# A change to a kernel

A Trainium2 kernel in raw Bass for eight cores. Each change is traced through the code before it is run; then its result is given, and at the end why.

## The inputs

From the reference program:

~~~python
kernel_name = 'mk_vit_tower_d1_tok_img768_r4_cf57db'
~~~

The reference program's inputs, by name, type and shape, before any split over the cores:

~~~text
x: float32 [32, 96, 96, 3]
L0_tok_W: float32 [768, 192]
L0_tok_b: float32 [192]
L0_tok_emb_table: float32 [38, 192]
L0_attn_w_qkv: float32 [576, 192]
L0_attn_w_proj: float32 [192, 192]
L0_attn_b_proj: float32 [192]
L0_ffn_ln1_g: float32 [192]
L0_ffn_ln1_b: float32 [192]
L0_ffn_in_proj_w: float32 [576, 192]
L0_ffn_in_proj_b: float32 [576]
L0_ffn_out_proj_w: float32 [192, 192]
L0_ffn_out_proj_b: float32 [192]
L0_ffn_ln2_g: float32 [192]
L0_ffn_ln2_b: float32 [192]
L0_ffn_router_w: float32 [8, 192]
L0_ffn_router_b: float32 [8]
L0_ffn_w1: float32 [8, 192, 768]
L0_ffn_b1: float32 [8, 768]
L0_ffn_w2: float32 [8, 768, 192]
L0_ffn_b2: float32 [8, 192]
~~~

## The kernel

This version passes the check below. Parts that the changes do not touch are left out, as marked.

~~~python
from contextlib import ExitStack
import numpy as np
import concourse.bass as bass
from concourse import mybir
F32 = mybir.dt.float32
ALU = mybir.AluOpType
ACT = mybir.ActivationFunctionType
AX = mybir.AxisListType
CORES, IMAGES, GRID, PATCH, D = 8, 32, 6, 16, 192
OWN = IMAGES // CORES
OTHERS = IMAGES - OWN
NPATCH = GRID * GRID
TOK = NPATCH + 1
S = TOK + 1
PADS = 64 - TOK
PD = PATCH * PATCH * 3
PC = PD // 128
PIECES = 3
KB = D // 2
OT = 2
PER = OWN // OT
OR = PER * S
XT = 8
XR = OTHERS * NPATCH // XT
TILES = OT + XT
TILE_ROWS = [OR] * OT + [XR] * XT
OWN_COLS = OWN * S
TR = PER * TOK
MC = OWN * TOK
COLS = OWN_COLS + OTHERS * NPATCH
H, DH = 12, 16
HU = 3
NU = H // HU
NG = NU // 2
R = HU * S
UW = 64
UNITS = IMAGES * NU
ITERS = 6
NP = H // 2
HG = H // 4
HP = 128
ALPHA = float(min(np.roots([1.0, 7.0, 15.0, 13.0]).real))
BETA = 7.0 + ALPHA
SHIFT = 13.0 / ALPHA / BETA
STEP = 0.25 * ALPHA * BETA
GROUPS = 4
E, DFF = 8, 768
FC = DFF // 128
EU = E * FC
RING = 12
H_BANKS = 6
FIRST_BLOCK = 8
BLOCKS = [range(0, FIRST_BLOCK)] + [range(j, min(j + H_BANKS, EU)) for j in range(FIRST_BLOCK, EU, H_BANKS)]
KC = D // 64
OUT_ROWS = [slice(0, 32), slice(32, TOK)]
def hidden_bank(j):
    return j % 4 if j < FIRST_BLOCK else (j - FIRST_BLOCK) % H_BANKS
SPREAD = 3
WARM_UP = 7
PE_LEAD = 109
FILL = {(0, 3): 3, (1, 3): 2, (0, 9): 7, (1, 9): 2, (0, 10): 2, (1, 12): 3}
GELU_FILL = 6
LATE = [(0, 11), (1, 11), (1, 12)]
EPS = 1e-5
SCALE = DH ** -0.5
ROOT = float(np.float32(np.sqrt(PADS)))
BIG = 3.0e38
CHUNK_TILES = 2
CHUNK_IMAGES = CHUNK_TILES * XR // NPATCH
CHUNKS = [(0, OWN, 0, OT)] + [(OWN + i * CHUNK_IMAGES, CHUNK_IMAGES, OT + i * CHUNK_TILES, CHUNK_TILES)
                              for i in range(XT // CHUNK_TILES)]
HALVES = 2
KEY_IMAGES = OWN + 2 * CHUNK_IMAGES
def key_image(img):
    return img if img < OWN else OWN + (img - OWN) % (2 * CHUNK_IMAGES)
HALF_ROWS = [slice(0, 64), slice(64, 128)]
BATCHES = [(0, OWN, g, 0) for g in range(NG)]
for chunk in range(1, len(CHUNKS)):
    first = CHUNKS[chunk][0]
    for i, n in ((0, OWN), (OWN, CHUNK_IMAGES - OWN)):
        BATCHES += [(first + i, n, g, chunk) for g in range(NG)]
def last_batch(chunk):
    return max(b for b, batch in enumerate(BATCHES) if batch[3] == chunk)
BATCH_UNITS = [n * HALVES for _, n, _, _ in BATCHES]
UNIT0 = [sum(BATCH_UNITS[:b]) for b in range(len(BATCHES))]
OWN_UNITS = OWN * NU
PAIRS = len(BATCHES) // NG
SUM_ROWS = 64 + HU * PAIRS
SUM_COLS = max(BATCH_UNITS) * S
C_ID = 0
C_SHIFT = C_ID + 128
C_W = C_SHIFT + S
C_HEAD = C_W + 1
C_ONE = C_HEAD + HU
C_HALF = C_ONE + 128
C_STACK = C_HALF + 1
C_SEL = C_STACK + 64
C_COLS = C_SEL + 64 + HU * (PAIRS - 1)
def build(nc, pat_own, pat_oth, w_tok, pos, b_tok, consts, wqk1, wv1, wproj1, bproj1, wqk2, bq2, bk2, wv2, bv2,
          wproj2, bproj2, affine, affine2, router, b_router, w1, w2, b1, b2, pick, out):
    with ExitStack() as ctx:
        embedding = ExitStack()
        scoring = ExitStack()
        def sb(name, shape, stack=ctx):
            return stack.enter_context(nc.sbuf_tensor(f"{name}_sb", shape, F32))
        def sem(name):
            return ctx.enter_context(nc.semaphore(name))
        def sems(name, n):
            return [sem(f"{name}{i}") for i in range(n)]
# ... lines 110 to 116 left out
        X = [sb(f"x_{s}", [128, NP, S]) for s in range(OWN)]
        V = [sb(f"v_{s}", [128, NP, S]) for s in range(OWN)]
        W = [sb(f"w_{s}", [128, NP, S]) for s in range(OWN)]
        gall = [sb(f"gall_{s}", [128, NP, S]) for s in range(OWN)]
        at = sb("at", [64 + S, OWN, H, S])
        ht = sb("ht", [128, RING, MC])
# ... lines 123 to 206 left out
        vs = sb("vs", [64 + S, OT, D])
        ubd = sb("ubd", [128, OWN, NP, 2 * DH])
        red = sb("red", [R, 2])
        diag, fin = sb("diag", [R, 2, R]), sb("fin", [128, 3])
        cinv = sb("cinv", [128, 1])
        idle = sb("idle", [128, 256])
        warm = sb("warm", [1, 1])
        ps = ctx.enter_context(nc.psum_tensor("ps", [128, 8, 512], F32))
# ... lines 215 to 217 left out
        u_bank = [sc_bank[0], sc_bank[1], qk_bank[0], cs_bank]
        inv_bank = [bank[0], bank[1], bank[4], qk_bank[1]]
        spread_max = bank[4][:, 256:512]
        chain_bank = [bank[0:4], bank[4:8]]
        def at2_bank(t, s):
            return chain_bank[t][(0, 3)[s % PER]]
        pair_bank = [ps[:, 2:4, :], ps[:, 6:8, :]]
        spread_bank = [bank[2], bank[5], bank[6]]
        h_bank, y_bank, out_bank = [bank[i] for i in (0, 1, 3, 4, 2, 5)], bank[7], [bank[4], bank[0]]
        tok_in, consts_in, pos_in = sems("tok_in", PIECES), sem("consts_in"), sems("pos_in", 2)
        patches_in = sems("patches_in", OT + XT)
        qk1_in, attn1_in, attn2_in, moe_in, w1_in, w2_in = (sem("qk1_in"), sem("attn1_in"), sem("attn2_in"), sem("moe_in"),
                                                           sem("w1_in"), sem("w2_in"))
        out_done = sem("out_done")
        idle_ready = sem("idle_ready")
        pos_ready, zeroed, zeroed2, cls_done = sems("pos_ready", 2), sem("zeroed"), sem("zeroed2"), sem("cls_done")
        dve_step = sem("dve_step")
        var2_done, veps2_done, rstd2_done = sems("var2_done", OT), sems("veps2_done", OT), sems("rstd2_done", OT)
        vepsu_done, rstdu_done = sems("vepsu_done", OT), sems("rstdu_done", OT)
        var_done, veps_done, rstd_done = sem("var_done"), sem("veps_done"), sem("rstd_done")
        emb_ps, h_done, xn_done, xt_ps, xt_sb = sem("emb_ps"), sem("h_done"), sem("xn_done"), sem("xt_ps"), sem("xt_sb")
        qk_ps, qk_sb = sem("qk_ps"), sem("qk_sb")
        sc_ps, sub_done, exp_done, rz_done, en_done, cs_ps = (sem("sc_ps"), sem("sub_done"), sem("exp_done"), sem("rz_done"),
                                                              sem("en_done"), sem("cs_ps"))
        an_done, at_ps, at_sb, gram_ps, gram_sb = sem("an_done"), sem("at_ps"), sem("at_sb"), sem("gram_ps"), sem("gram_sb")
        v_ps, v_sb, u_ps, u_sb = sem("v_ps"), sem("v_sb"), sem("u_ps"), sem("u_sb")
        diag_done, spread_ps, cinv_done = sem("diag_done"), sem("spread_ps"), sem("cinv_done")
        x_done, x_seen, half_ps, r_done, vw_done = (sems("x_done", OWN), sems("x_seen", OWN), sems("half_ps", OWN),
                                                    sems("r_done", OWN), sems("vw_done", OWN))
        zeroed3 = sem("zeroed3")
        bias_ps, bias_sb = sem("bias_ps"), sem("bias_sb")
        nt_ps, nt_sb, proj_ps = sem("nt_ps"), sem("nt_sb"), sem("proj_ps")
        hown_b, h2_done, u_done, ub_done, xn2_done = sem("hown_b"), sem("h2_done"), sem("u_done"), sem("ub_done"), sem("xn2_done")
        x2_ps, x2_sb, qk2_ps, qk2_sb0, qk2_sb1 = sem("x2_ps"), sem("x2_sb"), sem("qk2_ps"), sem("qk2_sb0"), sem("qk2_sb1")
        v2_ps, v2_sb = sems("v2_ps", OT), sem("v2_sb")
        sc2_ps, sub2_done, exp2_done, an2_done = sem("sc2_ps"), sem("sub2_done"), sem("exp2_done"), sem("an2_done")
        at2_ps, at2_sb, ot_ps, ot_sb, mix_ps = (sem("at2_ps"), sems("at2_sb", PER), sem("ot_ps"),
                                                          sem("ot_sb"), sem("mix_ps"))
        xp_done, xm_n, xm_ps, xm_sb, router_ps, lsh_done, pe8_done = (sem("xp_done"), sem("xm_n"), sem("xm_ps"), sem("xm_sb"),
                                                                      sem("router_ps"), sem("lsh_done"), sem("pe8_done"))
        cmb_done, cmbt_ps, cmbt_sb, cb_ps, cb_sb0, cb_sb1 = (sem("cmb_done"), sem("cmbt_ps"), sem("cmbt_sb"), sem("cb_ps"),
                                                             sem("cb_sb0"), sem("cb_sb1"))
        h_ps, gelu_done, hc_done, down_done, yt_sb, yo_ps, outs_done = (
            sem("h_ps"), sem("gelu_done"), sem("hc_done"), sem("down_done"), sems("yt_sb", OT), sem("yo_ps"),
            sem("outs_done"))
        hacc_done = sem("hacc_done")
        cmbt_zero, warm_done, v2_end, yt_zero = sem("cmbt_zero"), sem("warm_done"), sem("v2_end"), sem("yt_zero")
        block = ctx.enter_context(nc.Block())
        GROUP_PIECES = HALVES + HU
        QK_PIECES = NG * GROUP_PIECES
        class Steps:
            def __init__(self, eng, sem_):
                self.eng, self.sem, self.n = eng, sem_, 0
            def done(self, ins):
                self.n += 1
                ins.then_inc(self.sem, 1)
            def wait(self):
                self.eng.wait_ge(self.sem, self.n)
        def tokens(ap):
            return ap.rearrange("p (s n) -> p s n", n=S)[:, :, 0:TOK]
        def token_cols(t):
            return slice(t * TR, (t + 1) * TR)
        def cols(i):
            return slice(i * OR, (i + 1) * OR) if i < OT else slice(OWN_COLS + (i - OT) * XR, OWN_COLS + (i - OT + 1) * XR)
        def wide(ap, n):
            return ap.unsqueeze(2).to_broadcast([ap.shape[0], ap.shape[1], n])
        def pairs(b):
            return b[0:HP, 0:NP * S].rearrange("p (a n) -> p a n", n=S)
        def images_of(t):
            return range(t * PER, (t + 1) * PER)
        def unit_view(b, n, w=S):
            return b[0:R, 0:n * w].rearrange("p (a n) -> p a n", n=w)
        PE_ORDER = ("E0 E1 E2 T0 W4 E3 T1 Q0 T2 E4 T3 S0 Q1 E5 S1 T4 E6 S2 T5 M0 Q2 M1 E7 S3 T6 E8 S4 T7 M2 "
                    "Q3 M3 E9 S5 T8 S6 T9 M4 Q4 C0 B14 C1 C2 A0 B15 B16 B17 A1 M5 V0 V1 G0 G1 M6 G2 M7 M8 G3").split()
        DVE_ORDER = ("F0 F1 B0 F2 B1 F3 B2 B3 F4 S0 S1 B4 N0 N1 F5 S2 S3 B5 N2 N3 F6 S4 S5 B6 N4 N5 F7 S6 S7 B7 N6 N7 F8 S8 S9 "
                     "B8 N8 N9 F9 S10 S11 B9 N10 S12 S13 N11 A0 N12 N13 S14 S15 S16 S17 N14 N15 N16 N17").split()
        ACT_ORDER = ("T0 T1 Q0 T2 T3 X0 X1 Q1 T4 X2 X3 T5 X4 X5 Q2 T6 X6 X7 T7 X8 X9 Q3 T8 X10 X11 T9 X12 X13 Q4 X14 A0 "
                     "X15 A1 X16 X17 V0 G0 G1 G2 G3").split()
        POOL_ORDER = "R2 R3 R4 C0 N0 N1 R5 N2 N3 R6 N4 N5 R7 N6 N7 R8 N8 N9 R9 N10 N11 N12 N13 H0 H1 N14 N15 N16 N17".split()
        SEQUENCE = [("I", t, k) for k in range(2 * ITERS) for t in range(OT)]
        SEQUENCE += [("C", 0, 0), ("C", 0, 1), ("C", 1, 0), ("C", 1, 1)]
        for k in range(2, 11):
            SEQUENCE += [("C", 0, k), ("C", 1, k)]
        def spread_copy(copy, i):
            n = min(SPREAD, E - i * SPREAD)
            return copy(cb[:, i * SPREAD:i * SPREAD + n, :],
                        spread_bank[i][:, 0:n * MC].rearrange("p (e n) -> p e n", e=n))
        def out_features(copy, t):
            return copy(yt[:, :, t * OR:(t + 1) * OR].rearrange("p c (s n) -> p c s n", n=S)[:, :, :, 0:TOK],
                        y_bank[:, 0:KC * MC].rearrange("p (c s n) -> p c s n", c=KC, n=TOK)[:, :, t * PER:(t + 1) * PER, :])
        def run_sequence(inverse, chain):
            for kind, t, k in SEQUENCE:
                if kind == "I":
                    inverse(t, k)
                else:
                    chain(t, k)
        def run_experts(units, down, chain):
            for n, block_units in enumerate(BLOCKS):
                units(block_units)
                if n == 0:
                    for t, k in LATE:
                        chain(t, k)
                elif down:
                    down(BLOCKS[n - 1])
            if down:
                down(BLOCKS[-1])
        def run(order, steps):
            for step in order:
                steps[step[0]](int(step[1:]))
        @block.sync
        def _(sp):
# ... lines 329 to 357 left out
            for e in range(E):
                sp.dma_start(w1t[:, e, :, :, :], w1[e]).then_inc(w1_in, 16)
            sp.wait_ge(cs_ps, len(BATCHES))
            for e in range(E):
                if e == 0:
                    for s in range(OWN):
                        sp.wait_ge(half_ps[s], 2 * ITERS)
                elif e % 2 == 0:
                    sp.wait_ge((h2_done, x2_ps, sc2_ps)[e // 2 - 1], OT)
                sp.dma_start(w2t[:, e, :], w2[e]).then_inc(w2_in, 16)
            for t in range(OT):
                sp.wait_ge(outs_done, t + 1)
                for rows in OUT_ROWS:
                    sp.dma_start(out[t * PER, rows, :], outs[rows, t, :]).then_inc(out_done, 16)
            sp.wait_ge(out_done, 16 * OWN * len(OUT_ROWS))
        QK1_IN, ATTN1_IN, ATTN2_IN, MOE_IN = 16 * 2, 16 * 4, 16 * 10, 16 * 6
        @block.tensor
        def _(pe):
            mm = nc.tensor.matmul
            def tr(dst, src, n):
                return nc.tensor.transpose(dst, src, ident[0:n, 0:n])
            def keep_busy(free_bank, n):
                for _ in range(n):
                    mm(free_bank[:, 0:128], idle[:, 0:128], idle[:, 0:128], start=True, stop=True)
            def fill(free_bank, n):
                for _ in range(n):
                    mm(free_bank[:, 0:256], idle[:, 0:128], idle[:, 0:256], start=True, stop=True)
            def clear(b):
                mm(b[:, 0:NP * S], idle[:, 0:128], idle[:, 0:NP * S], start=True, stop=True)
            for _ in range(PE_LEAD):
                pe.nop(nofuse=True)
            pe.wait_ge(idle_ready, 1)
            for b in at_bank:
                fill(b[:, NP * S:], 1)
            def embed(i):
                if i > 0:
                    pe.wait_ge(patches_in[i], 16)
                if i >= 2:
                    pe.wait_ge(h_done, i - 1)
                m = TILE_ROWS[i]
                for k in range(PC):
                    if i == 0 and k % (PC // PIECES) == 0:
                        pe.wait_ge(tok_in[k // (PC // PIECES)], 32)
                    src = pt_own[:, i, k, :] if i < OT else pt_oth[:, i - OT, k, :]
                    last = mm(emb_bank[i % 2][0:m, 0:D], src, wtok[:, k, :], start=(k == 0), stop=(k == PC - 1))
                last.then_inc(emb_ps, 1)
            def turn(i):
                if i == 0:
                    pe.wait_ge(consts_in, 16)
                pe.wait_ge(xn_done, i + 1)
                if i >= 1:
                    pe.wait_ge(xt_sb, i)
                m = TILE_ROWS[i]
                tr(tr_bank[0:KB, 0:m], xn[0:m, i % 2, 0:KB], m)
                tr(tr_bank[0:KB, 128:128 + m], xn[0:m, i % 2, KB:D], m).then_inc(xt_ps, 1)
            def qk(chunk):
                first, n, t0, nt_ = CHUNKS[chunk]
                cs = slice(cols(t0).start, cols(t0 + nt_ - 1).stop)
                width = cs.stop - cs.start
                if chunk == 0:
                    pe.wait_ge(qk1_in, QK1_IN)
                pe.wait_ge(xt_sb, t0 + nt_)
                for g in range(NG):
                    if chunk >= 1:
                        pe.wait_ge(qk_sb, (chunk - 1) * QK_PIECES + (g + 1) * GROUP_PIECES)
                    for kind in range(2):
                        dst = qk_bank[g][:, kind * width:(kind + 1) * width]
                        mm(dst, wqk[0][0][:, 2 * g + kind, :], xt[:, 0, cs], start=True, stop=False)
                        last = mm(dst, wqk[0][1][:, 2 * g + kind, :], xt[:, 1, cs], start=False, stop=True)
                    last.then_inc(qk_ps, 1)
            def batch_scores(b):
                g = b % NG
                img, n, _, chunk = BATCHES[b]
                pe.wait_ge(qk_sb, QK_PIECES * chunk + GROUP_PIECES * (g + 1))
                if b == 2:
                    pe.wait_ge(cls_done, 2 * NG)
                if b >= 2:
                    pe.wait_ge(sub_done, b - 1)
                for i in range(n):
                    c = i * HALVES * S
                    last = mm(sc_bank[g][0:R, c:c + HALVES * S], qm[:, g, img + i, :, :].rearrange("p h n -> p (h n)"),
                              kt[:, g, key_image(img + i), :, :].rearrange("p k n -> p (k n)"), start=True, stop=True)
                last.then_inc(sc_ps, 1)
            def scores(pair):
                for g in range(NG):
                    batch_scores(NG * pair + g)
            def sums(pair):
                pe.wait_ge(en_done, NG * (pair + 1))
                for g, rows in enumerate(HALF_ROWS):
                    b = NG * pair + g
                    n = BATCH_UNITS[b]
                    mm(cs_bank[rows, 0:n * S], sel[pair], ex[:, UNIT0[b]:UNIT0[b] + n, :].rearrange("p u n -> p (u n)"),
                       start=(pair == 0), stop=(pair == PAIRS - 1)).then_inc(cs_ps, 1)
            def clear_inverse(s):
                if s == 0:
                    pe.wait_ge(h_done, TILES)
                if s == 2:
                    pe.wait_ge(xt_sb, TILES)
                if s == 3:
                    pe.wait_ge(qk_sb, QK_PIECES * len(CHUNKS))
                clear(inv_bank[s])
            def own_rows(s):
                return slice(s % PER * 64, s % PER * 64 + S)
            def own_at(pair):
                pe.wait_ge(an_done, 2)
                for t in range(NU):
                    for s in range(pair * PER, (pair + 1) * PER):
                        last = mm(at_bank[pair][own_rows(s), t * R:(t + 1) * R], an[:, s, t, :], ident[0:R, 0:R],
                                  start=True, stop=True)
                last.then_inc(at_ps, 1)
            def own_v(pair):
                if pair == 0:
                    pe.wait_ge(attn1_in, ATTN1_IN)
                    pe.wait_ge(qk_sb, QK_PIECES * (len(CHUNKS) - 1) + GROUP_PIECES)
                for k in range(2):
                    for s in range(pair * PER, (pair + 1) * PER):
                        last = mm(qk_bank[0][own_rows(s), pair * D:(pair + 1) * D], xt[:, k, s * S:(s + 1) * S], wv[0][k][:, :],
                                  start=(k == 0), stop=(k == 1))
                last.then_inc(v_ps, 1)
            def own_gram(s):
                pe.wait_ge(at_sb, 1 if s == 0 else OT)
                if s >= 2:
                    pe.wait_ge(gram_sb, s - 1)
                for h in range(H):
                    p, rows = h // 2, slice(h % 2 * 64, h % 2 * 64 + S)
                    last = mm(emb_bank[s % 2][rows, p * S:(p + 1) * S], at[own_rows(s), s // PER, h, :],
                              at[own_rows(s), s // PER, h, :], start=True, stop=True)
                last.then_inc(gram_ps, 1)
            def own_u(s):
                if s < 2:
                    pe.wait_ge(sub_done, len(BATCHES) - 1 + s)
                if s == 0:
                    pe.wait_ge(v_sb, 1)
                for h in range(H):
                    p, rows = h // 2, slice(h % 2 * 64, h % 2 * 64 + S)
                    last = mm(u_bank[s][rows, p * DH:(p + 1) * DH], at[own_rows(s), s // PER, h, :], vs[own_rows(s), s // PER, h * DH:(h + 1) * DH],
                              start=True, stop=True)
                last.then_inc(u_ps, 1)
            run(PE_ORDER, {"W": lambda n: fill(cs_bank, n), "E": embed, "T": turn, "Q": qk, "S": scores, "M": sums, "A": own_at, "G": own_gram, "V": own_v,
                           "C": clear_inverse, "B": batch_scores})
            pe.wait_ge(sub_done, len(BATCHES))
            fill(sc_bank[1], 1)
            pe.wait_ge(diag_done, 2)
            mm(spread_max[:, 0:2 * R], ones[0:R, :], diag[:, :, :].rearrange("p a n -> p (a n)"), start=True, stop=True)\
                .then_inc(spread_ps, 1)
            for s in range(PER):
                own_u(s)
            clear_inverse(OWN - 1)
            def taken(sem_, n):
                pe.wait_ge(sem_, n)
                pe.sem_inc(sem_, -n)
            def products(s, left, right, seen=None):
                for h in range(H):
                    p, half, rows = h // 2, HALF_ROWS[h % 2], slice(h % 2 * 64, h % 2 * 64 + S)
                    last = mm(inv_bank[s][rows, p * S:(p + 1) * S], left[half, p, :], right[half, p, :], start=True, stop=True)
                    if h == 0 and seen:
                        last.then_inc(seen, 1)
                last.then_inc(half_ps[s], 1)
            def square(s):
                taken(x_done[s], 1)
                products(s, X[s], X[s], x_seen[s])
            def multiply(s):
                taken(vw_done[s], 2)
                products(s, V[s], W[s])
            def project(src, l, t, dst):
                n = (NG, HG)[l]
                for g in range(n):
                    last = mm(dst, src[:, t, g, :], wproj[l][:, g, :], start=(g == 0), stop=(g == n - 1))
                return last
            def features(t, dst):
                tr(dst[0:KB, 0:OR], xn2[:, t, 0:KB], OR)
                return tr(dst[0:KB, OR:2 * OR], xn2[:, t, KB:D], OR)
            def values2(t, i):
                tok = slice((t * PER + i) * S, (t * PER + i + 1) * S)
                dst = chain_bank[t][1][0:S, i * D:(i + 1) * D]
                mm(dst, x2[0][:, tok], wv[1][0][:, :], start=True, stop=False)
                mm(dst, x2[1][:, tok], wv[1][1][:, :], start=False, stop=True).then_inc(v2_ps[t], 1)
            def chain(t, k):
                C = chain_bank[t]
                tok = slice(t * OR, (t + 1) * OR)
                images = range(t * PER, (t + 1) * PER)
                if k == 0:
# ... lines 540 to 542 left out
                    for s in images:
                        for p in range(NP):
                            g, j = p // 3, p % 3
                            c = g * OR + s % PER * S
                            last = mm(C[0][j * 32:(j + 1) * 32, c:c + S], ubd[0:64 + S, s, p, :], X[s][0:64 + S, p, :], start=True, stop=True)
                    last.then_inc(nt_ps, 1)
                    if t == 0:
# ... lines 550 to 554 left out
                if k == 1 and t == 1:
                    pe.wait_ge(attn2_in, ATTN2_IN)
                    for g in range(HG):
                        last = mm(C[2][0:OR, 0:D], bv[:, g, :], wproj[1][:, g, :], start=(g == 0), stop=(g == HG - 1))
                    last.then_inc(bias_ps, 1)
                if k == 3:
                    pe.wait_ge(xn2_done, t + 1)
                    features(t, C[0]).then_inc(x2_ps, 1)
                if k == 4:
# ... lines 564 to 566 left out
                    for g in range(NG):
                        if t == 1 and g == 0:
                            pe.wait_ge(bias_sb, 1)
                        for kind in range(2):
                            dst = C[2 + g][:, kind * OR:(kind + 1) * OR]
                            mm(dst, wqk[1][0][:, 2 * g + kind, :], x2[0][:, tok], start=True, stop=False)
                            last = mm(dst, wqk[1][1][:, 2 * g + kind, :], x2[1][:, tok], start=False, stop=True)
                        last.then_inc(qk2_ps, 1)
                if k == 5:
                    for g, ready in enumerate((qk2_sb0, qk2_sb1)):
# ... lines 577 to 579 left out
                        for s in images:
                            c = s % PER * HALVES * S
                            last = mm(C[2 + g][0:R, c:c + HALVES * S], qm2[:, g, s, :, :].rearrange("p h n -> p (h n)"),
                                      kt2[:, g, s, :, :].rearrange("p k n -> p (k n)"), start=True, stop=True)
                    last.then_inc(sc2_ps, 1)
                    if t == OT - 1:
# ... lines 586 to 593 left out
                if k == 7:
# ... lines 595 to 599 left out
                    for s in images:
                        for h in range(H):
                            c = h // 4 * OR + s % PER * S
                            last = mm(C[2][h % 4 * 32:(h % 4 + 1) * 32, c:c + S], v2[0:TOK, s, h * DH:h * DH + 32], at[0:TOK, s, h, :],
                                      start=True, stop=True)
                    last.then_inc(ot_ps, 1)
                if k == 8:
# ... lines 607 to 613 left out
                if k == 10:
# ... lines 615 to 617 left out
                    for c in range(KC):
                        last = mm(C[2][0:TR, 0:E], xm[0:64, c, token_cols(t)], wr[:, c, :], start=(c == 0), stop=(c == KC - 1))
                    last.then_inc(router_ps, 1)
                if k == 11:
                    pe.wait_ge(cmb_done, t + 1)
                    tr(C[2][0:E, 0:TR], cmb[0:TR, t, :], TR).then_inc(cmbt_ps, 1)
                if k == 12:
                    pe.wait_ge(cmbt_sb, OT)
                    for e in range(E):
                        i = e % SPREAD * MC
                        last = mm(spread_bank[e // SPREAD][:, i:i + MC], pickt[:, e, :], cmbt[:, :], start=True, stop=True)
                        if e % SPREAD == SPREAD - 1 or e == E - 1:
                            last.then_inc(cb_ps, 1)
            def hidden(units):
                for j in range(units.start, units.stop, 2):
# ... lines 633 to 640 left out
                    elif j >= 4:
                        pe.wait_ge(gelu_done, j + 2 - (4 if j < FIRST_BLOCK + 4 else H_BANKS))
                    for c in range(KC):
                        for i, rows in enumerate(HALF_ROWS):
                            last = mm(h_bank[hidden_bank(j + i)][:, 0:MC], w1t[rows, e, f // 2, c, :], xm[rows, c, :],
                                      start=(c == 0), stop=(c == KC - 1))
                            if c == KC - 1:
                                last.then_inc(h_ps, 1)
            def down(units):
                if units.start == 0:
                    pe.wait_ge(w2_in, 16 * E)
                    for c in range(KC):
                        mm(y_bank[0:64, c * MC:(c + 1) * MC], b2t[:, c * 64:(c + 1) * 64], cmbt[:, :],
                           start=(c == 0), stop=False)
                for j in range(units.start, units.stop, 2):
                    pe.wait_ge(hc_done, j + 2)
                    for c in range(KC):
                        for i, rows in enumerate(HALF_ROWS):
                            e, f = (j + i) // FC, (j + i) % FC
                            last = mm(y_bank[rows, c * MC:(c + 1) * MC], w2t[:, e, f * D + c * 64:f * D + (c + 1) * 64],
                                      ht[:, (j + i) % RING, :], start=(j == 0 and i == 1 and c == 0), stop=(j + 2 == EU and c == KC - 1))
                            if c == KC - 1:
# ... lines 663 to 668 left out
            def busy_chain(t, k):
                keep_busy(y_bank if k > 9 else bank[3], FILL.get((t, k), 0))
                chain(t, k)
            run_sequence(lambda t, k: None, busy_chain)
            run_experts(hidden, down, busy_chain)
            for t in range(OT):
                pe.wait_ge(yt_sb[t], 1)
                tok = slice(t * OR, (t + 1) * OR)
                for c in range(KC):
                    last = mm(out_bank[t][0:OR, c * 64:(c + 1) * 64], yt[:, c, tok], stack, start=True, stop=True)
                last.then_inc(yo_ps, 1)
        @block.scalar
        def _(act):
            def copy(dst, src, scale=1.0):
                return nc.scalar.activation(dst, src, ACT.Copy, scale=scale)
            def turned(i):
                act.wait_ge(xt_ps, i + 1)
                m = TILE_ROWS[i]
                copy(xt[:, :, cols(i)], tr_bank[0:KB, 0:256].rearrange("p (k n) -> p k n", k=2)[:, :, 0:m]).then_inc(xt_sb, 1)
            def qk(chunk):
                first, n, _, _ = CHUNKS[chunk]
                toks = (0, S) if chunk == 0 else (1, TOK)
                width = n * (toks[1] - toks[0])
                if chunk == 0:
# ... lines 693 to 696 left out
                for g in range(NG):
                    act.wait_ge(qk_ps, chunk * NG + g + 1)
                    keys, queries = [qk_bank[g][:, i * width:(i + 1) * width].rearrange("p (b n) -> p b n", b=n) for i in range(2)]
                    for half, rows in enumerate(HALF_ROWS):
                        place = key_image(first)
                        copy(kt[rows, g, place:place + n, half, toks[0]:toks[1]], keys[rows]).then_inc(qk_sb, 1)
                    for h in range(HU):
                        copy(qm[:, g, first:first + n, h, toks[0]:toks[1]], queries, head[h]).then_inc(qk_sb, 1)
            def exp(b):
                act.wait_ge(sub_done, b + 1)
                part = ex[:, UNIT0[b]:UNIT0[b] + BATCH_UNITS[b], :]
                nc.scalar.activation(part, part, ACT.Exp, scale=SCALE).then_inc(exp_done, 1)
            def own_at(pair):
                act.wait_ge(at_ps, pair + 1)
                copy(at[0:64 + S, pair, :, :], at_bank[pair][0:64 + S, 0:H * S].rearrange("p (h n) -> p h n", n=S)).then_inc(at_sb, 1)
            def own_v(_):
                act.wait_ge(v_ps, OT)
                copy(vs[:, :, :], qk_bank[0][0:64 + S, 0:OT * D].rearrange("p (s n) -> p s n", s=OT)).then_inc(v_sb, 1)
            def own_g(s):
                act.wait_ge(gram_ps, s + 1)
                copy(gall[s][0:HP, :, :], pairs(emb_bank[s % 2])).then_inc(gram_sb, 1)
            def own_u(s):
                if s == 0:
                    act.wait_ge(zeroed3, 1)
                act.wait_ge(u_ps, s + 1)
                for h in range(2):
                    rows = slice(h * 64, h * 64 + S)
                    copy(ubd[rows, s, :, h * DH:(h + 1) * DH],
                         u_bank[s][rows, 0:NP * DH].rearrange("p (a n) -> p a n", n=DH)).then_inc(u_sb, 1)
            run(ACT_ORDER, {"T": turned, "Q": qk, "X": exp, "A": own_at, "V": own_v, "G": own_g})
            def inverse(t, k):
                if t == k == 0:
                    act.wait_ge(cinv_done, 1)
                    act.wait_ge(gram_sb, OWN)
                    for s in (1, 3):
                        copy(X[s][0:HP, :, :], gall[s][0:HP, :, :], cinv[0:HP, :]).then_inc(x_done[s], 1)
                    for s in range(PER):
                        own_u(s)
                if k % 2 == 1:
                    for s in images_of(t):
                        act.wait_ge(half_ps[s], k + 1)
                        copy(X[s][0:HP, :, :], pairs(inv_bank[s]), STEP).then_inc(x_done[s], 1)
            def affine_out(dst, src, c, done):
                nc.scalar.activation(dst, src, ACT.Identity, bias=aff[:, c + 1:c + 2], scale=aff[:, c:c + 1]).then_inc(done, 1)
            def chain(t, k):
                C = chain_bank[t]
                tok = slice(t * OR, (t + 1) * OR)
                images = slice(t * PER, (t + 1) * PER)
                if k == 0:
                    act.wait_ge(nt_ps, t + 1)
                    copy(nt[:, t, :, :], C[0][0:KB, 0:NG * OR].rearrange("p (g n) -> p g n", g=NG)).then_inc(nt_sb, 1)
                    if t == 0:
                        own_u(PER)
# ... lines 750 to 769 left out
                if k == 6:
                    if t == 0:
                        for i in range(OT):
                            act.wait_ge(v2_ps[i], PER)
                            copy(v2[:, i * PER:(i + 1) * PER, 0:D],
                                 chain_bank[i][1][0:S, 0:PER * D].rearrange("p (s n) -> p s n", s=PER)).then_inc(v2_sb, 1)
                    act.wait_ge(at2_ps, PER * t + 1)
                    copy(at[0:TOK, t * PER, :, :], at2_bank(t, 0)[0:TOK, 0:H * S].rearrange("p (h n) -> p h n", n=S))\
                        .then_inc(at2_sb[0], 1)
                if k == 7:
                    act.wait_ge(ot_ps, t + 1)
                    copy(ot[:, t, :, :], C[2][:, 0:HG * OR].rearrange("p (g n) -> p g n", g=HG)).then_inc(ot_sb, 1)
                if k == 9:
                    act.wait_ge(xm_ps, t + 1)
# ... lines 784 to 792 left out
                if k == 11:
                    act.wait_ge(cmbt_ps, t + 1)
                    if t == 0:
                        act.wait_ge(cmbt_zero, 1)
                    copy(cmbt[0:E, token_cols(t)], C[2][0:E, 0:TR]).then_inc(cmbt_sb, 1)
                if k == 12:
                    for i in range(0, -(-E // SPREAD), 2):
                        act.wait_ge(cb_ps, i + 1)
                        spread_copy(copy, i).then_inc(cb_sb0, 1)
            def gelu(units):
                for j in units:
                    e, f = j // FC, j % FC
                    act.wait_ge(h_ps, j + 1)
                    if j >= RING:
                        act.wait_ge(down_done, j - RING + 1)
                    nc.scalar.activation(ht[:, j % RING, :], h_bank[hidden_bank(j)][:, 0:MC], ACT.Gelu, bias=b1t[:, e, f:f + 1])\
                        .then_inc(gelu_done, 1)
            run_sequence(inverse, chain)
            nc.scalar.activation(warm[:, :], idle[0:1, 0:1], ACT.Gelu).then_inc(warm_done, 1)
            act.wait_ge(warm_done, 1)
            run_experts(gelu, None, chain)
            act.wait_ge(down_done, EU)
            act.wait_ge(yt_zero, 1)
            for t in range(OT):
                out_features(copy, t).then_inc(yt_sb[t], 1)
            for t in range(OT):
                act.wait_ge(outs_done, t + 1)
# ... lines 820 to 822 left out
        def _(dve):
            VE = nc.vector
            st = Steps(dve, dve_step)
            def front(i):
                m = TILE_ROWS[i]
                pattern = 0 if i < OT else 1 + (i - OT) % 2
                h = hown[:, i, :] if i < OT else hx[:, i % 2, :]
                dve.wait_ge(emb_ps, i + 1)
                if i in (0, OT):
                    dve.wait_ge(pos_ready[i // OT], 1)
                if i >= OT + 2:
                    dve.wait_ge(xn_done, i - 1)
                VE.tensor_tensor(h, emb_bank[i % 2][0:m, 0:D], posb[0:m, pattern, :], ALU.add).then_inc(h_done, 1)
                dve.wait_ge(h_done, i + 1)
                st.done(VE.bn_stats(stats[0:m, i % 2, :], h))
                st.wait()
                VE.bn_aggr(mv[0:m, i % 2, :], stats[0:m, i % 2, :]).then_inc(var_done, 1)
            def back(i):
                m, p = TILE_ROWS[i], i % 2
                h = hown[:, i, :] if i < OT else hx[:, p, :]
                dve.wait_ge(rstd_done, i + 1)
                if i >= 2:
                    dve.wait_ge(xt_ps, i - 1)
                VE.tensor_scalar(xn[0:m, p, :], h, mv[0:m, p, 0:1], rstd[0:m, p:p + 1], ALU.subtract, ALU.mult).then_inc(xn_done, 1)
            def shift(b):
                n, u0 = BATCH_UNITS[b], UNIT0[b]
                src = unit_view(sc_bank[b % 2], n)
                dve.wait_ge(sc_ps, b + 1)
                st.done(VE.tensor_reduce(mx[:, u0:u0 + n], src, axis=AX.X, op=ALU.max))
                st.wait()
                VE.tensor_tensor(ex[:, u0:u0 + n, :], src, wide(mx[:, u0:u0 + n], S), ALU.subtract).then_inc(sub_done, 1)
            def norm(b):
                n, u0 = BATCH_UNITS[b], UNIT0[b]
                us = slice(u0, u0 + n)
                dve.wait_ge(exp_done, b + 1)
                st.done(VE.tensor_reduce(zs[:, us], ex[:, us, :], axis=AX.X, op=ALU.add))
                st.wait()
                st.done(VE.scalar_tensor_tensor(zr[:, us], ex[:, us, S - 1], float(PADS - 1), zs[:, us], ALU.mult, ALU.add))
                st.wait()
                VE.reciprocal(rz[:, us], zr[:, us]).then_inc(rz_done, 1)
                dve.wait_ge(rz_done, b + 1)
                st.done(VE.tensor_tensor(rowsum[:, us], zr[:, us], rz[:, us], ALU.mult))
            def own_a(_):
                dve.wait_ge(consts_in, 16)
                for g in range(NG):
                    dve.wait_ge(en_done, g + 1)
                    units = ex[:, UNIT0[g]:UNIT0[g] + BATCH_UNITS[g], :].rearrange("p (s k) n -> p s k n", k=HALVES)
                    st.done(VE.tensor_scalar(an[:, :, g * HALVES:(g + 1) * HALVES, :], units, wcol, None, ALU.mult))
                st.wait()
                for g in range(NG):
                    pad = an[:, :, g * HALVES:(g + 1) * HALVES, S - 1]
                    VE.tensor_scalar(pad, pad, ROOT, None, ALU.mult).then_inc(an_done, 1)
            def own_u(s):
                dve.wait_ge(zeroed3, 1)
                dve.wait_ge(u_ps, s + 1)
                for h in range(2):
                    rows = slice(h * 64, h * 64 + S)
                    VE.tensor_copy(ubd[rows, s, :, h * DH:(h + 1) * DH],
                                   u_bank[s][rows, 0:NP * DH].rearrange("p (a n) -> p a n", n=DH)).then_inc(u_sb, 1)
            VE.memset(idle[:, :], 0.0).then_inc(idle_ready, 1)
            st.done(VE.memset(red[:, :], 0.0))
            run(DVE_ORDER, {"F": front, "B": back, "S": shift, "N": norm, "A": own_a})
            st.wait()
            st.done(VE.tensor_reduce(red[:, 0:1], rowsum[:, :], axis=AX.X, op=ALU.max))
            st.wait()
            VE.tensor_scalar(diag[:, 0, :], ident[0:R, 0:R], red[:, 0:1], None, ALU.mult).then_inc(diag_done, 1)
            dve.wait_ge(cs_ps, len(BATCHES))
            st.done(VE.tensor_reduce(red[0:SUM_ROWS, 1:2], cs_bank[0:SUM_ROWS, 0:SUM_COLS], axis=AX.X, op=ALU.max))
            st.wait()
# ... lines 892 to 901 left out
            def inverse(t, k):
                n = k // 2
                if t == k == 0:
                    dve.wait_ge(gram_sb, OWN)
                    for s in (0, 2):
                        VE.tensor_scalar(X[s][0:HP, :, :], gall[s][0:HP, :, :], cinv[0:HP, :], None, ALU.mult).then_inc(x_done[s], 1)
                if k % 2 == 0:
                    for s in images_of(t):
                        dve.wait_ge(half_ps[s], k + 1)
                        VE.scalar_tensor_tensor(W[s][0:HP, :, :], pairs(inv_bank[s]), 1.0 / ALPHA, X[s][0:HP, :, :],
                                                ALU.mult, ALU.add).then_inc(vw_done[s], 1)
                        dve.wait_ge(r_done[s], n + 1)
                        VE.scalar_tensor_tensor(V[s][0:HP, :, :], pairs(inv_bank[s]), -1.0 / BETA, V[s][0:HP, :, :],
                                                ALU.mult, ALU.add).then_inc(vw_done[s], 1)
            def moments(t, src, after_, count):
                dve.wait_ge(after_, count)
                st.done(VE.bn_stats(stat2[:, t, :], src))
                st.wait()
                VE.bn_aggr(mv2[:, t, :], stat2[:, t, :]).then_inc(var2_done[t], 1)
            def normalize(t, dst, src, rs, rs_done, nth, done):
                dve.wait_ge(rs_done, nth)
                VE.tensor_scalar(dst, src, mv2[:, t, 0:1], rs[:, t:t + 1], ALU.subtract, ALU.mult).then_inc(done, 1)
            def chain(t, k):
                C = chain_bank[t]
# ... lines 926 to 1010 left out
            def weigh(units):
                if units.start == 0:
                    dve.wait_ge(cb_sb0, 2)
                    dve.wait_ge(cb_sb1, 1)
                for j in units:
                    dve.wait_ge(gelu_done, j + 1)
                    VE.tensor_tensor(ht[:, j % RING, :], ht[:, j % RING, :], cb[:, j // FC, :], ALU.mult).then_inc(hc_done, 1)
# ... lines 1018 to 1026 left out
        def _(pool):
            G = nc.gpsimd
            def inv_sqrt(dst, ve, var, nth, var_done, veps_done, rstd_done, factor=None, eps=EPS):
                pool.wait_ge(var_done, nth)
                if factor:
                    G.tensor_scalar(ve, var, factor, eps, ALU.mult, ALU.add).then_inc(veps_done, 1)
                else:
                    G.tensor_scalar(ve, var, eps, None, ALU.add).then_inc(veps_done, 1)
                pool.wait_ge(veps_done, nth)
                G.tensor_tensor(dst, ve, minus_half[0:dst.shape[0], :], ALU.pow).then_inc(rstd_done, 1)
            def tile(i):
                m, p = TILE_ROWS[i], i % 2
                inv_sqrt(rstd[0:m, p:p + 1], veps[0:m, p:p + 1], mv[0:m, p, 1:2], i + 1, var_done, veps_done, rstd_done)
            def softmax(b):
                us = slice(UNIT0[b], UNIT0[b] + BATCH_UNITS[b])
                pool.wait_ge(rz_done, b + 1)
                G.tensor_tensor(ex[:, us, :], ex[:, us, :], wide(rz[:, us], S), ALU.mult).then_inc(en_done, 1)
            def class_token(_):
                pool.wait_ge(qk_sb, QK_PIECES)
                for g in range(NG):
                    G.tensor_copy(qm[:, g, OWN:, :, 0], qm[:, g, 0, :, 0].unsqueeze(1).to_broadcast([128, OTHERS, HU]))\
                        .then_inc(cls_done, 1)
                    G.tensor_copy(kt[:, g, OWN:, :, 0], kt[:, g, 0, :, 0].unsqueeze(1).to_broadcast([128, KEY_IMAGES - OWN, HALVES])).then_inc(cls_done, 1)
# ... lines 1050 to 1061 left out
            def residual(t):
                if t == 0:
                    pool.wait_ge(attn1_in, ATTN1_IN)
                pool.wait_ge(xn_done, t + 1)
                G.tensor_tensor(hown[:, t, :], hown[:, t, :], bproj[0][:, :], ALU.add).then_inc(hown_b, 1)
            run(POOL_ORDER, {"R": tile, "C": class_token, "N": softmax, "H": residual})
            def inverse(t, k):
                if k % 2 == 0:
                    for s in images_of(t):
                        pool.wait_ge(x_seen[s], k // 2 + 1)
                        G.tensor_tensor(V[s][0:HP, :, :], X[s][0:HP, :, :], shift_eye.unsqueeze(1).to_broadcast([HP, NP, S]), ALU.add)\
                            .then_inc(r_done[s], 1)
            def chain(t, k):
# ... lines 1075 to 1093 left out
def core_images(c):
    return [(c * OWN + i) % IMAGES for i in range(IMAGES)]
def kernel(**inputs):
# ... lines 1097 to 1101 left out
    def by_feature(rows):
        return rows.reshape(rows.shape[0], PC, 128).transpose(2, 1, 0)
# ... lines 1104 to 1116 left out
    consts[:, C_STACK:C_STACK + 64] = np.tile(np.eye(64, dtype=f), (2, 1))
# ... lines 1118 to 1128 left out
    UF = HU * DH
    def qk_columns(w):
        o = np.zeros((w.shape[1], 2 * NG, 128), f)
        for g in range(NG):
            for kind in range(2):
                for half in range(2):
                    r0 = (1 - kind) * D + (2 * g + half) * UF
                    o[:, 2 * g + kind, half * 64:half * 64 + UF] = w[r0:r0 + UF].T
        return o
    def qk_layout(w):
        return qk_columns(w)
    def v_dense(w):
        return w[2 * D:].T
    def proj_dense(w):
        return w.T.reshape(NG, KB, D).transpose(1, 0, 2)
    def by_head(rows):
        o = np.zeros((4, 32, HG, rows.shape[1]), f)
        o[:, 0:DH] = rows.reshape(HG, 4, DH, rows.shape[1]).transpose(1, 2, 0, 3)
        return o.reshape(128, HG, rows.shape[1])
# ... lines 1148 to 1157 left out
    for n, name in enumerate(("g", "b")):
# ... lines 1159 to 1161 left out
        for c in range(KC):
            affine2[:, 2 * c + n] = np.tile(v2[c * 64:(c + 1) * 64], 2)
# ... lines 1164 to 1166 left out
    shared = {
        "w_tok": a["L0_tok_W"].reshape(PC, 128, D).transpose(1, 0, 2), "pos": pos, "b_tok": b_tok, "consts": consts,
        "wqk1": qk_layout(wq), "wv1": v_dense(wq), "wproj1": proj_dense(a["L0_attn_w_proj"]),
        "bproj1": np.tile(a["L0_attn_b_proj"], (OR, 1)),
        "wqk2": qk_layout(wi), "bq2": bq2, "bk2": bk2, "wv2": v_dense(wi),
        "bv2": by_head(np.tile(bi[2 * D:, None], (1, OR))),
        "wproj2": by_head(a["L0_ffn_out_proj_w"].T), "bproj2": np.tile(a["L0_ffn_out_proj_b"], (OR, 1)), "affine": affine,
        "affine2": affine2, "router": a["L0_ffn_router_w"].T.reshape(KC, 64, E).transpose(1, 0, 2), "b_router": np.tile(a["L0_ffn_router_b"], (OR, 1)),
# ... lines 1175 to 1189 left out
    aps = {k: nc.dram_tensor(k, v.shape, F32, kind="ExternalInput").ap() for k, v in in_maps[0].items()}
    out = nc.dram_tensor("out", (OWN, TOK, D), F32, kind="ExternalOutput").ap()
# ... lines 1192 to 1195 left out
~~~

## The check

Each version is built for the chip and then run in the instruction-level simulator with its race detector on. The run must end, and the outputs must be finite and agree with the reference within bounds. A version can fail by a data race, a semaphore race, a deadlock, NaN or inf, wrong values, a read of memory that it has not written, or a refusal by the build. The simulator fills memory that was never written with NaN and refuses most reads of bytes that still belong to an earlier tile.

## Change 1, to the kernel above

~~~diff
--- before.py
+++ after.py
@@ -57,7 +57,7 @@
     return j % 4 if j < FIRST_BLOCK else (j - FIRST_BLOCK) % H_BANKS
 SPREAD = 3
 WARM_UP = 7
-PE_LEAD = 109
+PE_LEAD = 125
 FILL = {(0, 3): 3, (1, 3): 2, (0, 9): 7, (1, 9): 2, (0, 10): 2, (1, 12): 3}
 GELU_FILL = 6
 LATE = [(0, 11), (1, 11), (1, 12)]
@@ -240,6 +240,7 @@
         sc_ps, sub_done, exp_done, rz_done, en_done, cs_ps = (sem("sc_ps"), sem("sub_done"), sem("exp_done"), sem("rz_done"),
                                                               sem("en_done"), sem("cs_ps"))
         an_done, at_ps, at_sb, gram_ps, gram_sb = sem("an_done"), sem("at_ps"), sem("at_sb"), sem("gram_ps"), sem("gram_sb")
+        cleared = sem("cleared")
         v_ps, v_sb, u_ps, u_sb = sem("v_ps"), sem("v_sb"), sem("u_ps"), sem("u_sb")
         diag_done, spread_ps, cinv_done = sem("diag_done"), sem("spread_ps"), sem("cinv_done")
         x_done, x_seen, half_ps, r_done, vw_done = (sems("x_done", OWN), sems("x_seen", OWN), sems("half_ps", OWN),
@@ -288,11 +289,11 @@
         def unit_view(b, n, w=S):
             return b[0:R, 0:n * w].rearrange("p (a n) -> p a n", n=w)
         PE_ORDER = ("E0 E1 E2 T0 W4 E3 T1 Q0 T2 E4 T3 S0 Q1 E5 S1 T4 E6 S2 T5 M0 Q2 M1 E7 S3 T6 E8 S4 T7 M2 "
-                    "Q3 M3 E9 S5 T8 S6 T9 M4 Q4 C0 B14 C1 C2 A0 B15 B16 B17 A1 M5 V0 V1 G0 G1 M6 G2 M7 M8 G3").split()
+                    "Q3 M3 E9 S5 T8 S6 T9 M4 Q4 M5 B14 V0 B15 B16 A0 B17 A1 M6 V1 G0 G1 G2 M7 M8 G3").split()
         DVE_ORDER = ("F0 F1 B0 F2 B1 F3 B2 B3 F4 S0 S1 B4 N0 N1 F5 S2 S3 B5 N2 N3 F6 S4 S5 B6 N4 N5 F7 S6 S7 B7 N6 N7 F8 S8 S9 "
                      "B8 N8 N9 F9 S10 S11 B9 N10 S12 S13 N11 A0 N12 N13 S14 S15 S16 S17 N14 N15 N16 N17").split()
-        ACT_ORDER = ("T0 T1 Q0 T2 T3 X0 X1 Q1 T4 X2 X3 T5 X4 X5 Q2 T6 X6 X7 T7 X8 X9 Q3 T8 X10 X11 T9 X12 X13 Q4 X14 A0 "
-                     "X15 A1 X16 X17 V0 G0 G1 G2 G3").split()
+        ACT_ORDER = ("T0 T1 Q0 T2 T3 X0 X1 Q1 T4 X2 X3 T5 X4 X5 Q2 T6 X6 X7 T7 X8 X9 Q3 T8 X10 X11 T9 Z0 Z1 Z2 X12 X13 Q4 Z3 X14 "
+                     "X15 A0 X16 X17 A1 V0 G0 G1 G2 G3").split()
         POOL_ORDER = "R2 R3 R4 C0 N0 N1 R5 N2 N3 R6 N4 N5 R7 N6 N7 R8 N8 N9 R9 N10 N11 N12 N13 H0 H1 N14 N15 N16 N17".split()
         SEQUENCE = [("I", t, k) for k in range(2 * ITERS) for t in range(OT)]
         SEQUENCE += [("C", 0, 0), ("C", 0, 1), ("C", 1, 0), ("C", 1, 1)]
@@ -382,8 +383,6 @@
             def fill(free_bank, n):
                 for _ in range(n):
                     mm(free_bank[:, 0:256], idle[:, 0:128], idle[:, 0:256], start=True, stop=True)
-            def clear(b):
-                mm(b[:, 0:NP * S], idle[:, 0:128], idle[:, 0:NP * S], start=True, stop=True)
             for _ in range(PE_LEAD):
                 pe.nop(nofuse=True)
             pe.wait_ge(idle_ready, 1)
@@ -448,18 +447,12 @@
                     n = BATCH_UNITS[b]
                     mm(cs_bank[rows, 0:n * S], sel[pair], ex[:, UNIT0[b]:UNIT0[b] + n, :].rearrange("p u n -> p (u n)"),
                        start=(pair == 0), stop=(pair == PAIRS - 1)).then_inc(cs_ps, 1)
-            def clear_inverse(s):
-                if s == 0:
-                    pe.wait_ge(h_done, TILES)
-                if s == 2:
-                    pe.wait_ge(xt_sb, TILES)
-                if s == 3:
-                    pe.wait_ge(qk_sb, QK_PIECES * len(CHUNKS))
-                clear(inv_bank[s])
             def own_rows(s):
                 return slice(s % PER * 64, s % PER * 64 + S)
             def own_at(pair):
                 pe.wait_ge(an_done, 2)
+                if pair == 0:
+                    pe.wait_ge(cleared, OWN - 1)
                 for t in range(NU):
                     for s in range(pair * PER, (pair + 1) * PER):
                         last = mm(at_bank[pair][own_rows(s), t * R:(t + 1) * R], an[:, s, t, :], ident[0:R, 0:R],
@@ -494,7 +487,7 @@
                               start=True, stop=True)
                 last.then_inc(u_ps, 1)
             run(PE_ORDER, {"W": lambda n: fill(cs_bank, n), "E": embed, "T": turn, "Q": qk, "S": scores, "M": sums, "A": own_at, "G": own_gram, "V": own_v,
-                           "C": clear_inverse, "B": batch_scores})
+                           "B": batch_scores})
             pe.wait_ge(sub_done, len(BATCHES))
             fill(sc_bank[1], 1)
             pe.wait_ge(diag_done, 2)
@@ -502,7 +495,7 @@
                 .then_inc(spread_ps, 1)
             for s in range(PER):
                 own_u(s)
-            clear_inverse(OWN - 1)
+            pe.wait_ge(cleared, OWN)
             def taken(sem_, n):
                 pe.wait_ge(sem_, n)
                 pe.sem_inc(sem_, -n)
@@ -723,7 +716,13 @@
                     rows = slice(h * 64, h * 64 + S)
                     copy(ubd[rows, s, :, h * DH:(h + 1) * DH],
                          u_bank[s][rows, 0:NP * DH].rearrange("p (a n) -> p a n", n=DH)).then_inc(u_sb, 1)
-            run(ACT_ORDER, {"T": turned, "Q": qk, "X": exp, "A": own_at, "V": own_v, "G": own_g})
+            def clear(s):
+                if s < 2:
+                    act.wait_ge(h_done, TILES)
+                else:
+                    act.wait_ge(*((xt_sb, TILES) if s == 2 else (qk_sb, QK_PIECES * len(CHUNKS))))
+                copy(inv_bank[s][32:64, 0:NP * S], idle[32:64, 0:NP * S]).then_inc(cleared, 1)
+            run(ACT_ORDER, {"Z": clear, "T": turned, "Q": qk, "X": exp, "A": own_at, "V": own_v, "G": own_g})
             def inverse(t, k):
                 if t == k == 0:
                     act.wait_ge(cinv_done, 1)
~~~

### Trace

1. The diff, in order.
 - `PE_LEAD` 109 to 125: more nops on the PE queue.
 - New semaphore `cleared`.
 - `PE_ORDER`: C0, C1 and C2 go, M5 moves ahead of B14, and V0, A0, M6 and V1 move.
 - `ACT_ORDER`: Z0 to Z3 are added, and A0 and A1 move later.
 - PE `clear` and `clear_inverse` go, and with them the waits on `h_done`, `xt_sb` and `qk_sb`.
 - `own_at(0)` gains a wait `cleared >= 3`.
 - The final `clear_inverse(OWN - 1)` becomes a wait `cleared >= 4`.
 - ACT gains `clear(s)`, a copy of `idle[32:64, 0:228]` into `inv_bank[s][32:64, 0:228]`.

2. Constants: TOK = 37, S = 38, NP = 6, NP*S = 228, H*S = 456, OR = 76, XR = 28*36/8 = 126, TILES = 10, HP = 128. QK_PIECES = 2*5 = 10, five chunks, so the last `qk_sb` value is 50. The PE nops touch no memory, and `pe.wait_ge(idle_ready, 1)` still follows them.

3. Operand legality of the new copy. The source is SBUF fp32, zeroed by `VE.memset(idle[:, :], 0.0)`. The destination is PSUM fp32, which ScalarE may write. The copy starts at partition 32 and covers 32 of them. ACT has no direct wait on `idle_ready`. However, `h_done` and `xt_sb` follow PE matmuls issued after the PE's `idle_ready` wait, so the order is carried. This closes.

4. Does Z deadlock? Z0 and Z1 wait for `h_done >= 10`, set by DVE F9. They stand after T9 on ACT, and T9 already needs B9, which follows F9. Z2 waits for `xt_sb >= 10`, which is ACT's own T9. Z3 waits for `qk_sb >= 50`, ACT's own Q4, which is earlier in the order. All are met.

5. Does the PE order deadlock? M5 waits for `en_done >= 12`, which is Pool N11. N11 needs DVE N11, after S12 and S13, whose scores come from PE S6, already issued. B14 waits for `sub_done >= 13`. V0 waits for `qk_sb >= 45`, from Q4. B15 waits for 14 and B16 for 15 (S14). A0 waits for `an_done` 2 and `cleared` 3, and Z2 precedes X12 on ACT. B17 waits for `sub_done >= 16`. ACT A0 follows X15, which needs only B15. ACT A1 follows X17, whose scores B17 precede PE A1. G0 waits for `at_sb` 1, and ACT V0 waits for `v_ps` 2 from V1, ahead of G0. G2 waits for `gram_sb` 1, from ACT G0. No cycle appears.

6. Do banks collide? The lines naming `emb_bank`, `tr_bank`, `qk_bank` and `at_bank` are left out. The removed waits tie bank[0] and bank[1] to `emb_bank` (`h_done`), bank[4] to `tr_bank` (`xt_sb`), and `inv_bank[3]` is `qk_bank[1]`. Z0 and Z1 run after the last embedding read, and A0 then waits for `cleared` 3, which covers the first three clears. After Z3, `qk_bank[1]` is next written by `products(3)`, behind `cleared >= 4`. V0 and V1 write `qk_bank[0]`. No race is found.

7. Does `own_at` on ACT read defined bytes? It reads `at_bank[pair][0:64 + S, 0:H * S]`, rows 0..101 and columns 0..455. Rows 0..37 and 64..101 come from `own_at`. Rows 38..63 come from Z for columns 0..227 and from the opening `fill(b[:, NP * S:],1)` for columns 228..483. The copy is fully covered.

8. Does `own_g` read only defined rows? It runs `copy(gall[s][0:HP, :, :], pairs(emb_bank[s % 2]))`, and `pairs` is `b[0:HP, 0:NP * S]`, so rows 0..127 and columns 0..227. `own_gram` writes rows 0..37 (even heads) and 64..101 (odd heads). Z covers 32..63. Rows 102..127 remain.

9. Who writes rows 102..127 of bank[0] now? `embed` writes `emb_bank[i % 2][0:m, 0:D]` with m = 76 or 126 and D = 192, so columns 192..227 are untouched, as are rows 126 and 127 in every column below 228. The opening fill starts at column 228. `own_at` writes only rows 0..37 and 64..101. The removed `clear` wrote `b[:, 0:NP * S]` on all 128 partitions and was the only printed writer of rows 102..127, columns 192..227. A matmul's inactive partitions keep their data, as the Trainium skill's PSUM page states, so `own_gram` does not fill them.

10. Could rows 102..127 be harmless? `products` contracts `left[half, p, :]` with `half = HALF_ROWS[1]` = 64..127, and X is built by copying `gall[s][0:HP]` times `cinv`. So rows 102..127 enter every odd-head sum. NaN there spreads to all odd-head blocks it touches. Columns 192..227 belong to p = 5 (190..227), so at least that pair becomes NaN. Elsewhere rows 102..125 hold stale embeddings where zeros are needed.

11. The other banks. `tr_bank` is written by `turn` only on rows 0..95 (KB = 96) and by `own_at` only on rows 0..37 and 64..101, so in columns 0..227 `inv_bank[2]` rows 102..127 were never written and are read by `pairs(inv_bank[2])` in DVE `inverse`. `spread_max` covers columns 256 and up only. `qk_bank[1]` was written on 128 rows by `qk`, so rows 102..111 hold old query values, finite and wrong.

12. Is a different writer possible? The printed PE stream up to G0 is complete, Pool cannot touch PSUM, and DVE's left-out lines follow its full order list. Nothing printed fills those rows before G0.

13. Weighing. Ordering and progress hold, with Z0 against the embedding reads closed by `act.wait_ge(h_done, TILES)`. The clear, however, covers one gap, rows 38..63, and leaves the second gap, 102..127, which is still copied and contracted. On every schedule the first meeting is ACT G0, which picks up unwritten PSUM, held as NaN by the simulator, and carries it into `gall`, X and the inverse. The forecast is non-finite values on the way. A report as an unwritten read is the near alternative, and stale finite rows rank behind.

Verdict before the run: it produces NaN or inf (chance of passing: 4 in 100).

### Result

The version read memory that it had not written, or went out of bounds.

~~~text
RuntimeError: Attempt to read data for psum tensor ps (id: 1) accessed memory that's partially uninitialized
~~~

## Trying a fix

Steps 9 and 11 found it: the unwritten part of `ps` is in rows 102..127 of `inv_bank`, which `clear(s)` no longer reaches with `[32:64, 0:NP * S]`. The repair can zero all 128 rows read through `pairs`, as the removed PE clear did, in all four banks.

~~~diff
--- before.py
+++ after.py
@@ -722,5 +722,5 @@
                 else:
                     act.wait_ge(*((xt_sb, TILES) if s == 2 else (qk_sb, QK_PIECES * len(CHUNKS))))
-                copy(inv_bank[s][32:64, 0:NP * S], idle[32:64, 0:NP * S]).then_inc(cleared, 1)
+                copy(inv_bank[s][:, 0:NP * S], idle[:, 0:NP * S]).then_inc(cleared, 1)
             run(ACT_ORDER, {"Z": clear, "T": turned, "Q": qk, "X": exp, "A": own_at, "V": own_v, "G": own_g})
             def inverse(t, k):
~~~

One ScalarE copy per bank now zeroes rows 0..127 and columns 0..227, so both row gaps are defined and zero. The counts 3 and 4 of `cleared` stay. The new overlap is with rows that `own_at`, `own_gram` and `products` write. Those writes come behind the `cleared` waits, and earlier uses are closed by `h_done`, `xt_sb` and `qk_sb`. What remains is a hidden fault in the reordered PE work or in left-out bank assignments. Chance of passing: 88 in 100.

The patched version passed the check.

The pass confirms that zeroing 128 rows on ScalarE satisfies the check, with the clears still off the PE and the counts of `cleared` unchanged; the patched version was not run on a chip. It cures the fault and gives up only the narrow row range of the new copies. The run does not show which bank was read first, nor which of the four wider clears it needs. No printed line shows another place to mend.

## Why change 1 failed

The rule that the run applied is that a read of partly uninitialized PSUM is refused. Before the change, the PE `clear` of `b[:, 0:NP * S]` on all 128 partitions protected the 128-row reads.

A chip would be harmed too (not run). The Trainium skill's PSUM page says that a written quadrant's inactive partitions keep their data, so stale values would enter the odd-head sums.

The trace in hindsight. The trace reached the true cause but forecast the wrong kind of failure. Steps 8 and 9 decide it.

Step 13 is false: "picks up unwritten PSUM, held as NaN by the simulator, and carries it into `gall`". The simulator refused the read instead; the trace ranked that second.

Step 11 is false: "rows 102..111 hold old query values". Columns 0..227 of `qk_bank[1]` hold keys, since kind 0 fills columns 0..251 in the last chunk.

Steps 6 to 9 and 11 lean on bank names whose lines are left out. The pass of the patched version settles, in the simulator, the order and deadlock doubts of steps 4 to 6.

To carry over. When a full-bank PSUM clear is narrowed to a row range, list every row gap that the later partial writes leave and compare it with the rows that each later copy and contraction reads. Here two head halves left two gaps, and only one was cleared.
